# A change to a kernel

A Trainium2 kernel in raw Bass. Each change is traced through the code before it is run; then its result is given, and at the end why.

## The inputs

From the reference program:

~~~python
kernel_name = 'mk_gnn_preln_d4_gnn_r16_37f8c3'
~~~

The reference program's inputs, by name, type and shape:

~~~text
x: float32 [3125, 64]
src: int32 [103125]
dst: int32 [103125]
edge_attr_32: float32 [103125, 32]
edge_attr_64: float32 [103125, 64]
edge_weight: float32 [103125]
edge_weight_n2: float32 [103125]
L0_gnn_W: float32 [64, 64]
L0_gnn_b: float32 [64]
L0_gnn_deg_coeff: float32 [2]
L0_gnn_coeff_param: float32 [3]
L0_gnn_scale_param: float32 [1]
L1_gnn_We: float32 [32, 64]
L1_gnn_be: float32 [64]
L1_gnn_W1: float32 [64, 64]
L1_gnn_b1: float32 [64]
L1_gnn_W2: float32 [64, 64]
L1_gnn_b2: float32 [64]
L1_gnn_eps_gin: float32 []
L1_gnn_gamma: float32 [64]
L1_gnn_beta: float32 [64]
L2_gnn_node_ln_w: float32 [64]
L2_gnn_node_ln_b: float32 [64]
L2_gnn_node_W: float32 [32, 64]
L2_gnn_node_b: float32 [32]
L2_gnn_edge_ln_w: float32 [64]
L2_gnn_edge_ln_b: float32 [64]
L2_gnn_edge_W: float32 [32, 64]
L2_gnn_edge_b: float32 [32]
L2_gnn_red_ln_w: float32 [64]
L2_gnn_red_ln_b: float32 [64]
L2_gnn_red_W: float32 [64, 64]
L2_gnn_red_b: float32 [64]
L3_gnn_W_l: float32 [64, 384]
L3_gnn_W_r: float32 [64, 384]
L3_gnn_att: float32 [6, 64]
L3_gnn_bias: float32 [64]
~~~

## The kernel

This version passes the check below. Parts that the changes do not touch are left out, as marked.

~~~python
import numpy as np
from contextlib import ExitStack, contextmanager
import concourse.bass as bass
from concourse import mybir
F32 = mybir.dt.float32
I32 = mybir.dt.int32
F16 = mybir.dt.float16
BF16 = mybir.dt.bfloat16
ALU = mybir.AluOpType
ACT = mybir.ActivationFunctionType
AX = mybir.AxisListType.X
DVE = mybir.EngineType.DVE
SP = mybir.EngineType.SP
P = 128
N = 3125
E = 103125
D = 64
# ... lines 18 to 20 left out
TILES = BATCHES * B
# ... lines 22 to 26 left out
NB = -(-(N + P) // P)
NPAD = NB * P
HALVED = NB // 2
LOWER = HALVED * P
PB = 2 * B
NR = -(-N // 64) * 64
MID = NR // 2
QUARTER = MID // 2
LIFT = 4096.0
EXPONENT = 0x7F800000
LEAST = 0x00800000
H = 6
HP = H // 2
HALF = D // 2
# ... lines 41 to 47 left out
class Ctx:
# ... lines 49 to 52 left out
    def sb(self, name, shape, dtype=F32):
        return self.stack.enter_context(self.nc.sbuf_tensor(self.phase + name, shape, dtype))
    def ps(self, name, shape, dtype=F32):
        return self.stack.enter_context(self.nc.psum_tensor(self.phase + name, shape, dtype))
    def sem(self, name):
        self.used.append(self.nc.alloc_semaphore(self.phase + name))
        return self.used[-1]
    def sems(self, *names):
        return [self.sem(n) for n in names]
# ... lines 62 to 71 left out
class Chain:
    def __init__(self, engine, sem):
        self.engine, self.sem, self.count = engine, sem, 0
    def __call__(self, ins):
        self.count += 1
        ins.then_inc(self.sem, 1)
        self.engine.wait_ge(self.sem, self.count)
# ... lines 79 to 121 left out
def wait_past(engine, sem, value):
    if not isinstance(value, int) or value > 0:
        engine.wait_ge(sem, value)
def over(ap, n):
    return ap.unsqueeze(2).to_broadcast([ap.shape[0], ap.shape[1], n])
def rows_over(ap, n):
    return ap.unsqueeze(1).to_broadcast([ap.shape[0], n, ap.shape[1]])
def tiles3(ap, a=B):
    return ap.rearrange("p (a b) -> p a b", a=a)
def setup(nc, k, ins):
    with Ctx(nc, "setup_") as c:
        loaded, chain_s, pool_s, act_s, z_ready, soft_ready, done, x_loaded = c.sems(
            "params_loaded", "dve_step", "pool_step", "act_step",
# ... lines 135 to 140 stand in the diff
        run_i = c.sb("src_run_i", [P, TILES], I32)
        run_h = c.sb("src_run_h", [P, TILES], F16)
        half_h = c.sb("src_in_half", [P, TILES], F16)
        side_h = c.sb("src_side", [P, 2, TILES], F16)
        half_ready = c.sem("src_halves_ready")
# ... lines 146 to 150 left out
        Wlr, tmp = c.sb("Wlr", [P, H * D]), c.sb("tmp", [P, H * D])
        Watt = c.sb("Watt", [P, H])
        loads = [
# ... lines 154 to 162 left out
            (k.nlw[:, :], ins["nlw"]), (k.nlb[:, :], ins["nlb"]),
            (k.elw[:, :], ins["elw"]), (k.elb[:, :], ins["elb"]), (k.eW[:, :], ins["eWT"]),
            (k.rlw[:, :], ins["rlw"]), (k.rlb[:, :], ins["rlb"]),
            (k.rW[0:D, :], ins["rWT"]), (k.rW[D:D + 1, :], ins["rb"]),
            (Wlr[0:D, :], ins["Wl"]), (Wlr[D:P, :], ins["Wr"]),
        ]
        for j in range(HP):
# ... lines 170 to 176 stand in the diff
                sp.dma_start(k.x[:, :, :], ins["x"].rearrange("(p b) d -> p b d", p=P)).then_inc(x_loaded, 16)
# ... lines 178 to 184 stand in the diff
                    sp.dma_start(k.scores_d[:, n:n + 1].rearrange("h a b e -> h (a b) e"), zeros[:, :]
                                 ).then_inc(zero_stored, 16)
# ... lines 187 to 190 left out
                sp.dma_start(k.t_half.rearrange("n e -> (n e)").rearrange("(p e) -> p e", p=P), half_h[:, :]
                             ).then_inc(run_stored, 16)
# ... lines 193 to 200 stand in the diff
                step = Chain(pool, pool_s)
                exact = dict(allow_small_or_imprecise_dtypes=True)
# ... lines 203 to 214 stand in the diff
                act.wait_ge(act_s, 2)
                act.activation(zc[:, :], zb[:, :], ACT.Exp, scale=-1.0).then_inc(act_s, 1)
                act.activation(small[:, 2:3], small[:, 1:2], ACT.Exp, scale=-1.0).then_inc(act_s, 1)
                act.activation(k.coeff_e[:, :], k.coeff_d[:, :], ACT.Exp).then_inc(act_s, 1)
                act.wait_ge(act_s, 5)
                act.activation(zb[:, :], zc[:, :], ACT.Ln, bias=1.0).then_inc(soft_ready, 1)
                act.activation(small[:, 3:4], small[:, 2:3], ACT.Ln, bias=1.0).then_inc(soft_ready, 1)
            @block.vector
            def _(dve):
                step = Chain(dve, chain_s)
                dve.memset(k.We[:, :], 0.0).then_inc(blocks_ready, 1)
                dve.memset(k.be_col[D:P, :], 0.0)
                dve.memset(zeros[:, :], 0.0).then_inc(zero_ready, 1)
                dve.memset(k.eps[:, :], 1e-5)
# ... lines 229 to 238 stand in the diff
                step(dve.tensor_copy(dst_f[:, :], k.dst_i[:, :]))
# ... lines 240 to 250 stand in the diff
                                       ALU.subtract))
                dve.tensor_scalar(za[:, :], w2[:, :], k.deg_coeff[:, 0:1], k.deg_coeff[:, 1:2],
# ... lines 253 to 255 left out
                dve.tensor_scalar(side_h[:, 0, :], run_i[:, :], float(LOWER), None, ALU.is_lt).then_inc(half_ready, 1)
                dve.tensor_scalar(side_h[:, 1, :], run_i[:, :], float(LOWER), None, ALU.is_ge).then_inc(half_ready, 1)
# ... lines 258 to 263 stand in the diff
                step(dve.scalar_tensor_tensor(small[:, 5:6], small[:, 0:1], 0.0, small[:, 3:4],
                                              ALU.max, ALU.add))
                step(dve.tensor_reduce(small[:, 6:7], k.coeff_e[:, :], AX, ALU.add))
# ... lines 267 to 269 left out
                                       ALU.mult))
# ... lines 271 to 318 stand in the diff
    def __init__(self, c, k):
        self.k = k
        self.var_ready, self.std_ready = c.sems("variance_ready", "std_ready")
        self.stat = c.sb("stat", [P, 4, NB])
        self.n_dve = self.n_act = 0
    def centered(self, dve, step, out, in_, tmp):
        s = self.stat
        self.n_dve += 1
        step(dve.scalar_tensor_tensor(out, over(s[:, 0, :], D), -1.0 / D, in_, ALU.mult, ALU.add))
        step(dve.tensor_tensor(tmp, out, out, ALU.mult))
        dve.tensor_reduce(s[:, 1, :], tmp, AX, ALU.add).then_inc(self.var_ready, 1)
    def inverse(self, dve, step):
        dve.wait_ge(self.std_ready, self.n_dve)
        step(dve.reciprocal(self.stat[:, 3, :], self.stat[:, 2, :]))
    def dve(self, dve, step, out, in_, tmp, relu=False):
        s, k = self.stat, self.k
        self.n_dve += 1
        step(dve.tensor_reduce(s[:, 0, :], in_, AX, ALU.add))
        step(dve.scalar_tensor_tensor(out, over(s[:, 0, :], D), -1.0 / D, in_, ALU.mult, ALU.add))
        step(dve.tensor_tensor(tmp, out, out, ALU.mult))
        dve.tensor_reduce(s[:, 1, :], tmp, AX, ALU.add).then_inc(self.var_ready, 1)
        dve.wait_ge(self.std_ready, self.n_dve)
        step(dve.reciprocal(s[:, 3, :], s[:, 2, :]))
        if relu:
            step(dve.scalar_tensor_tensor(out, out, 0.0, over(s[:, 3, :], D), ALU.max, ALU.mult))
        else:
            step(dve.tensor_tensor(out, out, over(s[:, 3, :], D), ALU.mult))
    def act(self, act):
        self.n_act += 1
# ... lines 348 to 393 stand in the diff
            "dve_step", "hb_ready", "sums_in_psum", "table_stored")
        norm = Norm(c, k)
        agg = c.ps("sums_ps", [P, 2048])
        with nc.Block() as block:
            @block.tensor
            def _(pe):
                for b in range(NB):
                    last = pe.matmul(agg[:, b * D:(b + 1) * D], block_columns(k.sums_t[:, :], b),
                                     k.stacked[:, :], start=True, stop=True)
                last.then_inc(agg_ready, 1)
            @block.sync
            def _(sp):
                sp.wait_ge(hb_ready, 1)
                sp.dma_start(k.t_h.rearrange("(p b) d -> p b d", p=P), k.t1[:, :, :]).then_inc(stored, 16)
                sp.wait_ge(stored, 16)
            @block.scalar
            def _(act):
                norm.act(act)
            @block.vector
            def _(dve):
                step = Chain(dve, step_s)
                dve.wait_ge(agg_ready, 1)
                step(dve.scalar_tensor_tensor(k.t1[:, :, :], k.wh[:, :, 0:D], k.coeff_s[:, 2:3],
                                              tiles3(agg[:, 0:NB * D], NB), ALU.mult, ALU.add))
                step(dve.tensor_tensor(k.x[:, :, :], k.x[:, :, :], k.t1[:, :, :], ALU.add))
                norm.dve(dve, step, k.h[:, :, :], k.x[:, :, :], k.t1[:, :, :], relu=True)
                dve.tensor_tensor(k.t1[:, :, :], k.h[:, :, :], rows_over(k.be[:, :], NB),
                                  ALU.add).then_inc(hb_ready, 1)
def node2(nc, k, ga):
    with Ctx(nc, "node2_") as c:
        (step_s, hT_ready, gin_ready, ones_ready, m1_ready, r_ready, m2_ready, copied, leaky, h_ready, zT_ready,
         zTs_ready, n_ready, hn_ready, lT_ready, lTs_ready, e_ready, stored, cleared) = c.sems(
# ... lines 426 to 428 left out
        norm = Norm(c, k)
        ps = c.ps("node_ps", [P, 4096])
        chunks = [range(b, min(NB, b + 4)) for b in range(0, NB, 4)]
        banks = [range(b, min(NB, b + 8)) for b in range(0, NB, 8)]
        parts = [range(0, 12), range(12, NB)]
        def cols(blocks):
            return slice(blocks[0] * P, (blocks[-1] + 1) * P)
        def rows(blocks):
            return slice(blocks[0], blocks[-1] + 1)
        both = k.acc_both.rearrange("p (q b) -> p b q", b=NB)
        m2 = tiles3(ps[:, 0:NB * D], NB)
        with nc.Block() as block:
            @block.tensor
            def _(pe):
# ... lines 443 to 451 left out
                def first(g):
                    pe.wait_ge(gin_ready, g + 1)
                    pe.matmul(ps[0:D, cols(chunks[g])].rearrange("p (b q) -> p b q", q=P), k.W1[:, :],
                              both[:, rows(chunks[g]), :], start=True, stop=True).then_inc(m1_ready, 1)
# ... lines 456 to 468 left out
                pe.wait_ge(copied, len(banks))
                for blocks in chunks:
                    pe.wait_ge(h_ready, 1 if blocks[-1] in parts[0] else 2)
# ... lines 472 to 500 left out
            def _(act):
                def relu(g):
# ... lines 503 to 526 left out
            def _(dve):
# ... lines 528 to 530 left out
                own = ps[0:D, 0:NPAD].rearrange("p (b q) -> p b q", b=NB)
# ... lines 532 to 552 left out
                for part in parts:
                    at = k.h[:, rows(part), :]
# ... lines 555 to 560 left out
                for i, bank in enumerate(banks):
                    at = k.wh[:, rows(bank), 0:HALF]
# ... lines 563 to 578 left out
            def _(sp):
                for h in (0, 1):
                    ga.load(sp, 0, h, 0, 0)
                sp.wait_ge(hn_ready, 1)
                sp.dma_start(k.t_hn.rearrange("(p b) d -> p b d", p=P),
                             k.wh[:, :, 0:HALF]).then_inc(stored, 16)
                sp.wait_ge(stored, 16)
def node3(nc, k):
    with Ctx(nc, "node3_") as c:
        step_s, a_ready, h_ready, stored = c.sems("dve_step", "sums_in_psum", "h_ready", "table_stored")
        norm = Norm(c, k)
        deg = c.sb("deg", [P, 2, NB])
        ps = c.ps("node_ps", [P, 8, 512])
# ... lines 592 to 594 left out
            def _(pe):
                pe.wait_ge(step_s, 1)
                for b in range(NB):
                    o = b % PER * (D + 1)
                    last = pe.transpose(ps[:, b // PER, o:o + D + 1], block_columns(k.acc[0], b),
                                        k.ident[0:D + 1, 0:D + 1])
                last.then_inc(a_ready, 1)
            @block.scalar
            def _(act):
                norm.act(act)
# ... lines 605 to 620 left out
            def _(sp):
                sp.wait_ge(h_ready, 1)
                sp.dma_start(k.t_h3.rearrange("(p b) d -> p b d", p=P), k.h[:, :, :]).then_inc(stored, 16)
                sp.wait_ge(stored, 16)
def node4(nc, k, out):
    L = 1.0507009873554805
    A = 1.6732632423543772
    with Ctx(nc, "node4_") as c:
        step_s, one_summed, two_summed, oT_ready, copied, o_ready, m_ready, e_ready, x_ready, stored = c.sems(
            "dve_step", "summed_by_gpsimd", "summed_by_vector", "heads_t_in_psum", "heads_t_ready", "heads_in_psum", "negative_part_ready", "exp_ready", "x_ready", "out_stored")
        ps = c.ps("node_ps", [P, 4096])
        half = NPAD // 1024 * 512
        oT = k.accT2[0:D, 0:NPAD]
        def part(acc, j):
            return acc[:, j * NPAD:(j + 1) * NPAD]
        with nc.Block() as block:
            @block.gpsimd
            def _(pool):
                nc.gpsimd.tensor_tensor(part(k.accT, 1), part(k.accT, 1), part(k.accT2, 1),
                                        ALU.add).then_inc(one_summed, 1)
            @block.tensor
            def _(pe):
                for i, (j, ready, count) in enumerate([(0, two_summed, 1), (2, two_summed, 2), (1, one_summed, 1)]):
                    pe.wait_ge(ready, count)
                    for o in range(0, NPAD, 512):
                        w = min(512, NPAD - o)
                        last = pe.matmul(ps[0:D, o:o + w], k.Wl_h[:, j, :], part(k.accT, j)[:, o:o + w],
                                         start=(i == 0), stop=(i == HP - 1))
                last.then_inc(oT_ready, 1)
                pe.wait_ge(copied, 2)
                for b in range(NB):
                    last = pe.transpose(ps[:, b * D:(b + 1) * D], block_columns(oT, b), k.ident[0:D, 0:D])
                last.then_inc(o_ready, 1)
            @block.scalar
            def _(act):
                act.wait_ge(oT_ready, 1)
                act.activation(oT[:, 0:half], ps[0:D, 0:half], ACT.Copy).then_inc(copied, 1)
                act.wait_ge(m_ready, 1)
                act.activation(k.t2[:, :, :], k.h[:, :, :], ACT.Exp).then_inc(e_ready, 1)
# ... lines 660 to 677 left out
            def _(sp):
                full = N // NB
                sp.wait_ge(x_ready, 1)
                sp.dma_start(out[0:full * NB, :].rearrange("(p b) d -> p b d", b=NB),
                             k.x[0:full, :, :]).then_inc(stored, 16)
                sp.dma_start(out[full * NB:N, :].rearrange("(p b) d -> p b d", p=1),
                             k.x[full:full + 1, 0:N - full * NB, :]).then_inc(stored, 16)
                sp.wait_ge(stored, 32)
class Gather:
    def __init__(self, c, k, table, slot, free, buffers=4):
        self.k, self.table, self.slot, self.free, self.buffers = k, table, slot, free, buffers
        self.idx = [c.sb(f"gather_idx{b}", [P, B], I32) for b in range(4)]
        self.gate = c.sem("pool_gate")
        self.idx_loaded = [c.sem(f"idx_loaded{b}") for b in range(4)]
        self.gathered = [c.sem(f"gathered{b}") for b in range(4)]
# ... lines 693 to 699 left out
    def gather(self, nc, pool, t, h, q, m, kept=None):
# ... lines 701 to 707 left out
        pool.sem_inc(self.gate, 1)
# ... lines 709 to 730 left out
def onehot(dve, k, out, t, h, row):
    a = row.shape[1]
    own = k.dst_rel[:, bass.ds(t * 2 * B + h * B, B)].unsqueeze(2).unsqueeze(3)
    return dve.tensor_tensor(out.rearrange("p b (a w) -> p b a w", a=a), own.to_broadcast([P, B, a, P // a]),
                             row.unsqueeze(1).to_broadcast([P, B, a, P // a]), ALU.is_equal)
def edge0(nc, k):
# ... lines 737 to 742 left out
    with Ctx(nc, "edge0_") as c:
# ... lines 744 to 762 left out
        idx_loaded = [c.sem(f"idx_loaded{q}") for q in (0, 1)]
        gathered = [c.sem(f"gathered{q}") for q in (0, 1)]
        rows_loaded = [c.sem(f"rows_loaded{h}") for h in (0, 1)]
        win_loaded = [c.sem(f"window_loaded{q}") for q in (0, 1)]
        (oht_ready, wc_ready, wc_read, hi_ready, lo_ready, hot_v, hot_a, used_v, used_a, away_done,
         all_summed, copied) = c.sems(
# ... lines 769 to 771 left out
        (prod_done, dot_done, norms_done, col_done, floor_done, recip_done, sim_done, pos_done, neg_done,
         signed_done, size_done, mag_done, minus_done, lift_done, scale_done, part_done, split_done, v_done) = c.sems(
# ... lines 774 to 780 stand in the diff
            return ring_v[(NV * q + BY_DVE.index(j)) % RING_V]
        def slot_a(j):
            return ring_a[BY_ACT.index(j) % RING_A]
        with nc.Block() as block:
            @block.sync
            def _(sp):
                def body(t, q, m):
                    wait_past(sp, gathered[q], 16 * PB * m)
                    sp.dma_start(idx[q][:, :], k.src_t[:, bass.ds(t * PB, PB)]).then_inc(idx_loaded[q], 16)
                    for h in (0, 1):
                        wait_past(sp, oht_ready, 2 * t + h - 1)
                        sp.dma_start(drow[h][:, :], k.dst_row[bass.ds(2 * t + h, 1), :].to_broadcast([P, ROWS])
                                     ).then_inc(rows_loaded[h], 16)
                    wait_past(sp, wc_ready, 3 * t - 3)
                    for h in (0, 1):
                        for j, base in enumerate(window_starts(nc, k, SP, t, h)):
                            sp.dma_start(win[q][:, h * B + j, :], k.t_wh[bass.ds(base, P), :]
                                         ).then_inc(win_loaded[q], 16)
# ... lines 799 to 805 stand in the diff
                    wait_past(pool, norms_done, t - 1)
                    pool.sem_inc(gate, 1)
                    for j in range(tiles_of(t)):
                        nc.gpsimd.indirect_dma_start(
                            g[q][:, j, :], None, k.t_wh[:, :],
                            bass.IndirectOffsetOnAxis(ap=idx[q][:, j:j + 1], axis=0)).then_inc(gathered[q], 16)
                by_parity(pool, body)
            @block.tensor
            def _(pe):
                def expand(t, q, m, part):
# ... lines 816 to 818 left out
                    wait_past(pe, wc_read, 3 * t + part)
# ... lines 820 to 853 left out
            def _(act):
                def rows(t, q, part):
                    a, b = PARTS[part]
                    act.wait_ge(wc_ready, 3 * t + part + 1)
                    wait_past(act, v_done, t - 1)
                    act.activation(wcs[q][:, a:b, :], parts_of(b - a), ACT.Copy).then_inc(wc_read, 1)
# ... lines 860 to 874 left out
                def body(t, q, m):
                    for a in (1, 2, 3):
                        if more(t, 2):
                            rows(t + 2, q, a - 1)
                        if BY_ACT[a] < tiles_of(t):
                            one(t, q, a)
                    if more(t, 1):
# ... lines 882 to 888 stand in the diff
            def _(dve):
                def spread(t, h):
                    dve.wait_ge(rows_loaded[h], 16 * (t + 1))
                    wait_past(dve, wc_ready, 3 * t - 1 + h)
                    dve.tensor_tensor(tiles3(oht[h][:, :]), tiles3(drow[h][:, :]),
                                      over(k.win_node[:, bass.ds(t * PB + h * B, B)], P),
                                      ALU.is_equal).then_inc(oht_ready, 1)
                def one(t, q, j):
# ... lines 897 to 899 left out
                    dve.tensor_scalar(slot_v(q, j)[:, :], k.node_row[:, :], col[q][:, j:j + 1],
                                      mag[q][:, j:j + 1], ALU.is_equal, ALU.mult).then_inc(hot_v, 1)
# ... lines 902 to 906 left out
                def dots(t, q):
                    dve.wait_ge(prod_done, t + 1)
                    dve.tensor_reduce(s[:, 0, :], prod, AX, ALU.add).then_inc(dot_done, 1)
                def both_norms(t, q):
# ... lines 911 to 913 left out
                    src = k.src_f[:, bass.ds(t * PB, PB)]
                    dve.tensor_scalar(s[:, 11, :], src, 0.0, float(MID), ALU.is_ge, ALU.mult).then_inc(part_done, 1)
# ... lines 916 to 928 left out
                def by_sign(t):
                    cols = bass.ds(t * PB, PB)
# ... lines 931 to 956 left out
                def split(t):
                    src = k.src_f[:, bass.ds(t * PB, PB)]
# ... lines 959 to 997 left out
                def body(t, q, m):
# ... lines 999 to 1039 left out
                    if more(t, 1):
                        weighted(n, o)
                        high(n, o)
# ... lines 1043 to 1049 stand in the diff
def run_marks(dve, k, ids, src, loop, turn, counts_t, carry_t, carry, ps, step, loaded, ready, turned, carry_ready, carried):
    own, T = ids[:, 1:TILES + 1], TILES
    step(dve.memset(turn[:, :, :], 0.0))
    step(dve.memset(carry_t[:, :], 0.0))
    dve.wait_ge(loaded, 48)
    step(dve.tensor_tensor(k.keeps[:, :], own, ids[:, 0:T], ALU.is_equal))
# ... lines 1056 to 1065 left out
    for i, (before, behind) in enumerate([(k.before, k.behind), (k.kept_before, k.kept_behind)]):
# ... lines 1067 to 1080 left out
def edge1(nc, k):
    RING = 13
    PART = [(NB * p // GROUP, NB * (p + 1) // GROUP) for p in range(GROUP)]
    with Ctx(nc, "edge1_") as c:
# ... lines 1085 to 1093 left out
        high_ready = c.sem("high_halves_ready")
# ... lines 1095 to 1098 left out
        row_ready = c.sem("columns_in_psum")
        ids = c.sb("dst_seq", [P, TILES + 2], I32)
        src = c.sb("src_seq", [P, TILES], I32)
# ... lines 1102 to 1107 left out
        marks_step, seq_loaded, marks_ready, marks_turned, count_ready, count_turned = c.sems(
            "marks_step", "sequences_loaded", "marks_ready", "marks_in_psum", "counts_carry_ready", "counts_carry_in_psum")
        idx_loaded = [c.sem(f"idx_loaded{p}") for p in range(TAKEN)]
        gathered = [c.sem(f"gathered{p}") for p in range(TAKEN)]
        ea_loaded = [c.sem(f"edge_attr_loaded{p}") for p in range(GROUP)]
        srcb_loaded = [c.sem(f"src_loaded{v}") for v in (0, 1)]
        added = [c.sem(f"added{j}") for j in range(B)]
        (oh_ready, m_ready, msg_ready, sums_ready, hot_ready, hot_used, rowsT_ready, prepared,
         gate) = c.sems(
            "onehot_ready", "msg_in_psum", "msg_ready", "sums_in_psum", "onehot_src_ready",
            "onehot_src_used", "src_rows_t_ready", "buffers_prepared", "pool_gate")
        with nc.Block() as block:
# ... lines 1120 to 1229 left out
            def _(act):
                def relu(gi, v, p):
# ... lines 1232 to 1308 left out
def edge2(nc, k, cat, ga, catTp_ready):
    with Ctx(nc, "edge2_") as c:
# ... lines 1311 to 1315 left out
        st = c.sb("stat", [P, 6, B])
# ... lines 1317 to 1331 left out
        row_ready = c.sem("columns_in_psum")
# ... lines 1333 to 1350 left out
        row, ec, rc = fixed[:, 0:P].unsqueeze(1), fixed[:, P:P + HALF], fixed[:, 2 * P:2 * P + D]
        with nc.Block() as block:
# ... lines 1353 to 1386 left out
            def _(pool):
                ga.loop(nc, pool, begun=True)
# ... lines 1389 to 1505 left out
            def _(dve):
# ... lines 1507 to 1543 left out
                def take(m, a):
# ... lines 1545 to 1549 left out
                    cols = slice(a * 512, (a + 1) * 512)
# ... lines 1551 to 1621 left out
def edge3a(nc, k):
    with Ctx(nc, "edge3a_") as c:
# ... lines 1624 to 1635 left out
        rows_ready = [c.sem(f"rows_loaded{h}") for h in (0, 1)]
        win_ready = [c.sem(f"window_loaded{h}") for h in (0, 1)]
        kept = [c.sem(f"rows_kept{b}") for b in range(4)]
        stored = [c.sem(f"scores_stored{h}") for h in (0, 1)]
# ... lines 1640 to 1645 left out
        with nc.Block() as block:
# ... lines 1647 to 1702 left out
            def _(pool):
                ga.loop(nc, pool, kept)
            @block.tensor
            def _(pe):
# ... lines 1707 to 1709 left out
                def turn(n, h, tt, q, m):
# ... lines 1711 to 1715 left out
                    for j in range(B):
                        cols = slice(j * P, (j + 1) * P)
# ... lines 1718 to 1833 left out
def softmax(nc, k):
# ... lines 1835 to 1837 left out
    with Ctx(nc, "softmax_") as c:
# ... lines 1839 to 1846 left out
        loaded, cleared, ahead, back, ends_ready, ends_turned, endsT_ready, carryT_ready, carry_turned, carry_ready = c.sems(
            "scores_loaded", "tables_cleared", "scanned_ahead", "scanned_back", "ends_ready", "ends_t_in_psum",
            "ends_t_ready", "carry_t_ready", "carry_in_psum", "carry_ready")
        from_before, from_behind, m_ready, p_ready, counted, total_ready, log_ready, inverted, a_ready, stored = c.sems(
# ... lines 1851 to 1854 left out
            def _(sp):
                runs = k.scores_d.rearrange("h n b e -> h (n b e)").rearrange("h (q e) -> q h e", q=Q)
                sp.dma_start(sc[EARLY_ROWS:Q, :, :], runs[EARLY_ROWS:Q, :, :]).then_inc(loaded, 16)
                for h in range(H):
                    sp.wait_ge(a_ready, h + 1)
                    sp.dma_start(runs[:, h, :], mx[:, h, :]).then_inc(stored, 16)
                sp.wait_ge(stored, 16 * H)
            @block.gpsimd
            def _(pool):
                nc.gpsimd.memset(k.accT2[:, :], 0.0)
            @block.tensor
            def _(pe):
                for i in range(4):
                    pe.wait_ge(ends_ready, i + 1)
                    pe.matmul(ends_ps[i % 2][0:SIDES2, 0:Q], ends[i][:, :], k.ident[:, :], start=True,
                              stop=True).then_inc(ends_turned, 1)
                    pe.wait_ge(carryT_ready, i + 1)
                    pe.matmul(carry_ps[i % 2][0:Q, 0:SIDES2], carryT[i][:, :], k.ident[0:SIDES2, 0:SIDES2], start=True,
                              stop=True).then_inc(carry_turned, 1)
# ... lines 1874 to 1984 left out
def edge3b(nc, k):
    POOL_T, ACT_T = range(0, 5), range(5, 8)
    with Ctx(nc, "edge3b_") as c:
# ... lines 1988 to 1995 left out
        row_ready = c.sem("columns_in_psum")
# ... lines 1997 to 2004 left out
        def weigh(engine, h, tiles):
            a, b = tiles[0], tiles[-1] + 1
            rows = st[h][:, a:b, :].unsqueeze(2).to_broadcast([P, b - a, H, D])
            weights = al[h][:, :, a:b].rearrange("p h b -> p b h").unsqueeze(3).to_broadcast([P, b - a, H, D])
            return engine.tensor_tensor(hp[h][:, a:b, :, :], rows, weights, ALU.mult)
        with nc.Block() as block:
            @block.sync
            def _(sp):
                def body(t, last):
                    for h in (0, 1):
# ... lines 2015 to 2017 left out
                        at = bass.ds(2 * t + h, 1)
# ... lines 2019 to 2027 left out
            def _(pool):
                pool.sem_inc(hp_pool, 2)
                def body(t, last):
                    for h in (0, 1):
                        if empty(last, h):
                            continue
                        n = 2 * t + h + 1
                        pool.wait_ge(st_ready[h], 16 * (t + 1))
                        pool.wait_ge(summed[B - 1], n)
                        pool.wait_ge(al_ready, n)
                        weigh(nc.gpsimd, h, POOL_T).then_inc(hp_pool, 1)
                pairs(pool, body)
# ... lines 2040 to 2115 left out
def build(nc, ins, out):
    k = Kept()
    dram = lambda name, shape: nc.dram_tensor(name, shape, F32).ap()
    k.t_wh = dram("table_wh", (NPAD, WH))
# ... lines 2120 to 2130 left out
    with Ctx(nc) as c:
        k.x = c.sb("x", [P, NB, D])
        k.h = c.sb("h", [P, NB, D])
        k.t1 = c.sb("t1", [P, NB, D])
        k.wh = c.sb("wh", [P, NB, WH])
# ... lines 2136 to 2143 left out
        k.ident = c.sb("ident", [P, P])
        k.row0 = c.sb("row0", [P, P])
        k.stacked = c.sb("stacked", [P, D])
        k.col0 = c.sb("col0", [P, 1])
# ... lines 2148 to 2151 left out
        k.center = c.sb("center", [D, D])
        k.W0 = c.sb("W0", [D + 1, D])
        widths = [2, 3, 1, 1, D, HALF, D, D, D, D, H * D]
        k.vectors = c.sb("vectors", [P, sum(widths)])
        (k.deg_coeff, k.coeff, k.scale, k.eps_gin, k.be, k.eb, k.gamma, k.beta, k.rb, k.bias3, k.att_row) = (
            k.vectors[:, sum(widths[:i]):sum(widths[:i + 1])] for i in range(len(widths)))
# ... lines 2158 to 2161 left out
        k.We = c.sb("We", [P, 4 * D])
# ... lines 2163 to 2165 left out
        k.nW = c.sb("nW", [D + 1, HALF])
        k.nlw = c.sb("nlw", [D, 1])
        k.nlb = c.sb("nlb", [D, 1])
        k.nWw = c.sb("nWw", [D, HALF])
        k.nWc = c.sb("nWc", [D, HALF])
        k.nc = c.sb("nc", [P, HALF])
        k.nlb_col = c.sb("nlb_col", [D + 1, P])
        k.elw = c.sb("elw", [D, 1])
        k.elb = c.sb("elb", [D, 1])
        k.eW = c.sb("eW", [D, HALF])
        k.rlw = c.sb("rlw", [D, 1])
        k.rlb = c.sb("rlb", [D, 1])
        k.rW = c.sb("rW", [D + 1, D])
        k.Wz = c.sb("Wz", [P, H * ZH])
        k.att_z = c.sb("att_z", [P, H * ZH])
        k.Wl_h = c.sb("Wl_h", [P, HP, D])
        k.eWw = c.sb("eWw", [D, HALF])
        k.rWw = c.sb("rWw", [D, D])
        k.eR = c.sb("eR", [P, HALF + D])
        k.rR = c.sb("rR", [P, 2 * D])
        k.ec = c.sb("ec", [P, HALF])
        k.rc = c.sb("rc", [P, D])
        k.elb_col = c.sb("elb_col", [D, P])
        k.rlb_col = c.sb("rlb_col", [D, P])
        with Ctx(nc, "layer0_") as layer:
            k.node_row = layer.sb("node_row", [P, MID], F16)
# ... lines 2192 to 2198 stand in the diff
            k.accT = layers.sb("accT", [P, HP * NPAD])
            k.hT = k.accT[0:D + 1, NPAD:2 * NPAD]
            k.acc_both = k.accT[:, 0:NPAD]
            k.acc = [k.accT[0:D + 1, 0:NPAD], k.accT[0:D + 1, 2 * NPAD:3 * NPAD]]
            k.t2 = k.accT[:, 2 * NPAD:2 * NPAD + NB * D].rearrange("p (b d) -> p b d", b=NB)
# ... lines 2204 to 2209 left out
            with Ctx(nc, "table2_") as shared:
                cat = [shared.sb(f"cat{b}", [P, B // 2, 2, D]) for b in range(4)]
                turned = shared.sem("cat_t_in_psum")
# ... lines 2213 to 2222 left out
def kernel(x, src, dst, edge_attr_32, edge_attr_64, edge_weight, edge_weight_n2, L0_gnn_W, L0_gnn_b,
# ... lines 2224 to 2230 left out
    def padded(a, rows, fill=0):
# ... lines 2232 to 2278 left out
    ins = {name[3:]: nc.dram_tensor(name, a.shape, mybir.dt.from_np(a.dtype), kind="ExternalInput").ap()
# ... lines 2280 to 2283 left out
~~~

## The check

Each version is built for the chip and then run in the instruction-level simulator with its race detector on. The run must end, and the outputs must be finite and agree with the reference within bounds. A version can fail by a data race, a semaphore race, a deadlock, NaN or inf, wrong values, a read of memory that it has not written, or a refusal by the build. The simulator fills memory that was never written with NaN and refuses most reads of bytes that still belong to an earlier tile.

## Change 1, to the kernel above

~~~diff
--- before.py
+++ after.py
@@ -135,6 +135,21 @@
             "softplus_arg_ready", "softplus_parts_ready", "fold_in_psum", "x_loaded")
         zero_ready, zero_stored, run_ready, run_stored, blocks_ready = c.sems(
             "zeros_ready", "zeros_stored", "src_numbers_ready", "src_numbers_stored", "blocks_cleared")
+        hT_ready, hTs_ready, wh_ready, wh_copied, nsq_ready, nrm_ready, table_stored, h_ready, ident_ready, folds_ready, cleared, rows_ready = c.sems(
+            "hT_in_psum", "hT_ready", "wh_in_psum", "wh_copied", "norm_square_ready", "norm_ready", "table_stored",
+            "h_ready", "ident_ready", "fold_factors_ready", "sums_cleared",
+            "node_row_ready")
+        nsq = c.sb("nsq", [P, NB])
+        hT = c.sb("h_t", [D + 1, NPAD])
+        ps = c.ps("node_ps", [P, 7 * 512])
+        fold = c.ps("fold_ps", [P, 512])
+        chunks = [range(b, min(NB, b + 4)) for b in range(0, NB, 4)]
+        banks = [range(b, min(NB, b + 8)) for b in range(0, NB, 8)]
+        wh_ps = tiles3(ps[:, 0:NB * D], NB)
+        def cols(blocks):
+            return slice(blocks[0] * P, (blocks[-1] + 1) * P)
+        def rows(blocks):
+            return slice(blocks[0], blocks[-1] + 1)
         zeros = c.sb("zeros", [H * B, P])
         w2 = c.sb("deg_v", [P, TILES])
         norm = Norm(c, k)
@@ -170,7 +185,7 @@
             for o in range(2):
                 loads.append((k.Wl_h[o * D:(o + 1) * D, j, :],
                               ins["Wl"][:, (2 * j + o) * D:(2 * j + o + 1) * D]))
-        blocks = [(k.We[32 * a:32 * a + 32, a * D:(a + 1) * D], ins["We"]) for a in range(4)]
+        blocks_of_We = [(k.We[32 * a:32 * a + 32, a * D:(a + 1) * D], ins["We"]) for a in range(4)]
         with nc.Block() as block:
             @block.sync
             def _(sp):
@@ -178,7 +193,7 @@
                 for dst, src in loads[9:]:
                     sp.dma_start(dst, src).then_inc(loaded, 16)
                 sp.wait_ge(blocks_ready, 1)
-                for dst, src in blocks:
+                for dst, src in blocks_of_We:
                     sp.dma_start(dst, src).then_inc(loaded, 16)
                 sp.wait_ge(zero_ready, 1)
                 for n in range(USED, BATCHES):
@@ -193,8 +208,11 @@
                 for i in (0, 1):
                     sp.dma_start(k.t_side[i].rearrange("n e -> (n e)").rearrange("(p e) -> p e", p=P), side_h[:, i, :]
                                  ).then_inc(run_stored, 16)
+                sp.wait_ge(nrm_ready, 1)
+                sp.dma_start(k.t_wh.rearrange("(p b) d -> p b d", p=P), k.wh[:, :, :]).then_inc(table_stored, 16)
+                sp.wait_ge(table_stored, 16)
                 sp.wait_ge(run_stored, 64)
-                sp.wait_ge(loaded, 16 * (len(loads) + len(blocks)))
+                sp.wait_ge(loaded, 16 * (len(loads) + len(blocks_of_We)))
                 sp.wait_ge(zero_stored, 16 * (BATCHES - USED))
             @block.gpsimd
             def _(pool):
@@ -203,12 +221,52 @@
                 pool.iota(k.row0[:, :], pattern=[[1, P]], base=0, channel_multiplier=0, **exact)
                 step(pool.iota(k.col0[:, :], pattern=[[0, 1]], base=0, channel_multiplier=1, **exact))
                 pool.iota(k.node_col[:, :], pattern=[[1, NB]], base=-MID, channel_multiplier=NB, **exact)
-                pool.iota(k.node_row[:, :], pattern=[[1, MID]], base=-QUARTER, channel_multiplier=0, **exact)
+                pool.iota(k.node_row[:, :], pattern=[[1, MID]], base=-QUARTER, channel_multiplier=0, **exact).then_inc(rows_ready, 1)
+                pool.wait_ge(rows_ready, 1)
+                nc.gpsimd.memset(hT[D:D + 1, :], 1.0).then_inc(cleared, 1)
+                pool.wait_ge(cleared, 1)
+                nc.gpsimd.memset(k.sums_t[:, :], 0.0).then_inc(cleared, 1)
+                pool.wait_ge(cleared, 2)
+            @block.tensor
+            def _(pe):
+                pe.wait_ge(ident_ready, 1)
+                for g, blocks in enumerate(chunks):
+                    pe.wait_ge(h_ready, 1 if blocks[-1] < NB // 2 else 2)
+                    for b in blocks:
+                        last = pe.transpose(ps[0:D, b * P:(b + 1) * P], k.h[:, b, :], k.ident[:, :])
+                    last.then_inc(hT_ready, 1)
+                pe.wait_ge(cleared, 1)
+                pe.wait_ge(loaded, 16 * (len(loads) + len(blocks_of_We)))
+                for g, blocks in enumerate(chunks):
+                    pe.wait_ge(hTs_ready, g + 1)
+                    for b in blocks:
+                        last = pe.matmul(ps[:, b * D:(b + 1) * D], hT[:, b * P:(b + 1) * P], k.W0[:, :],
+                                         start=True, stop=True)
+                    if g % 2 or g == len(chunks) - 1:
+                        last.then_inc(wh_ready, 1)
+                pe.wait_ge(folds_ready, 1)
+                for o in (0, D):
+                    pe.matmul(fold[o:o + D, 0:HALF], k.center[:, :], k.eWw[:, :], start=True, stop=True)
+                    pe.matmul(fold[o:o + D, 64:64 + D], k.center[:, :], k.rWw[:, :], start=True, stop=True)
+                pe.matmul(fold[0:D, 256:256 + HALF], k.center[:, :], k.nWw[:, :], start=True, stop=True)
+                pe.matmul(fold[:, 320:320 + HALF], k.nlb_col[:, :], k.nW[:, :], start=True, stop=True)
+                pe.matmul(fold[:, 128:128 + HALF], k.elb_col[:, :], k.eW[:, :],
+                          start=True, stop=True)
+                pe.matmul(fold[:, 192:192 + D], k.rlb_col[:, :], k.rW[0:D, :],
+                          start=True, stop=True).then_inc(done, 1)
             @block.scalar
             def _(act):
                 for dst, src in loads[:9]:
                     act.dma_start(dst, src).then_inc(loaded, 16)
                 norm.act(act)
+                for g, blocks in enumerate(chunks):
+                    act.wait_ge(hT_ready, g + 1)
+                    act.activation(hT[0:D, cols(blocks)], ps[0:D, cols(blocks)], ACT.Copy).then_inc(hTs_ready, 1)
+                for i, bank in enumerate(banks):
+                    act.wait_ge(wh_ready, i + 1)
+                    act.activation(k.wh[:, rows(bank), 0:D], wh_ps[:, rows(bank), :], ACT.Copy).then_inc(wh_copied, 1)
+                act.wait_ge(nsq_ready, 1)
+                act.activation(k.wh[:, :, D], nsq[:, :], ACT.Sqrt).then_inc(nrm_ready, 1)
                 act.wait_ge(z_ready, 1)
                 act.activation(zb[:, :], za[:, :], ACT.Abs).then_inc(act_s, 1)
                 act.activation(small[:, 1:2], small[:, 0:1], ACT.Abs).then_inc(act_s, 1)
@@ -229,10 +287,22 @@
                 dve.memset(k.tiny[:, :], 1e-30)
                 dve.memset(k.nothing[:, :], 0.0)
                 step(dve.memset(k.coeff_s[:, :], 0.0))
+                dve.wait_ge(pool_s, 1)
+                step(dve.tensor_tensor(k.ident[:, :], k.row0[:, :],
+                                       k.col0[:, :].to_broadcast([P, P]), ALU.is_equal))
+                dve.sem_inc(ident_ready, 1)
+                step(dve.tensor_scalar(k.center[:, :], k.ident[0:D, 0:D], -1.0 / D, None, ALU.add))
+                step(dve.tensor_tensor(k.stacked[:, :], k.ident[:, 0:D], k.ident[:, D:P], ALU.add))
+                step(dve.tensor_scalar(k.stacked[:, :], k.stacked[:, :], 1.0 / LIFT, None, ALU.mult))
                 dve.wait_ge(x_loaded, 16)
-                norm.dve(dve, step, k.h[:, :, :], k.x[:, :, :], k.t1[:, :, :], relu=True)
-                dve.wait_ge(loaded, 16 * (len(loads) + len(blocks)))
-                dve.wait_ge(pool_s, 1)
+                step(dve.tensor_reduce(norm.stat[:, 0, :], k.x[:, :, :], AX, ALU.add))
+                norm.centered(dve, step, k.h[:, :, :], k.x[:, :, :], k.t1[:, :, :])
+                norm.inverse(dve, step)
+                for part in (slice(0, NB // 2), slice(NB // 2, NB)):
+                    at = k.h[:, part, :]
+                    dve.scalar_tensor_tensor(at, at, 0.0, over(norm.stat[:, 3, part], D), ALU.max,
+                                             ALU.mult).then_inc(h_ready, 1)
+                dve.wait_ge(loaded, 16 * (len(loads) + len(blocks_of_We)))
                 step(dve.tensor_copy(k.src_f[:, :], k.src_i[:, :]))
                 dve.tensor_scalar(run_h[:, :], run_i[:, :], float(-MID), None, ALU.add).then_inc(run_ready, 1)
                 step(dve.tensor_scalar(k.be_col[0:D, :], k.be_col[0:D, :], LIFT, None, ALU.mult))
@@ -240,11 +310,6 @@
                 step(dve.tensor_copy(zc[:, :], base_i[:, :]))
                 step(dve.tensor_tensor(k.dst_rel[:, :], dst_f[:, :], zc[:, :], ALU.subtract))
                 step(dve.tensor_scalar(k.win_node[:, :], zc[:, :], k.col0[:, :], None, ALU.add))
-                step(dve.tensor_tensor(k.ident[:, :], k.row0[:, :],
-                                       k.col0[:, :].to_broadcast([P, P]), ALU.is_equal))
-                step(dve.tensor_scalar(k.center[:, :], k.ident[0:D, 0:D], -1.0 / D, None, ALU.add))
-                step(dve.tensor_tensor(k.stacked[:, :], k.ident[:, 0:D], k.ident[:, D:P], ALU.add))
-                step(dve.tensor_scalar(k.stacked[:, :], k.stacked[:, :], 1.0 / LIFT, None, ALU.mult))
                 step(dve.tensor_copy(small[:, 0:1], k.scale[:, :]))
                 step(dve.tensor_reduce(small[:, 4:5], k.coeff[:, :], AX, ALU.max))
                 step(dve.tensor_scalar(k.coeff_d[:, :], k.coeff[:, :], small[:, 4:5], None,
@@ -258,6 +323,41 @@
                 dve.wait_ge(half_ready, 2)
                 dve.scalar_tensor_tensor(half_h[:, :], side_h[:, 1, :], -float(LOWER), run_i[:, :], ALU.mult,
                                          ALU.add).then_inc(half_ready, 1)
+                step(dve.tensor_scalar(k.eWw[:, :], k.eW[:, :], k.elw[:, :], None, ALU.mult))
+                step(dve.tensor_scalar(k.rWw[:, :], k.rW[0:D, :], k.rlw[:, :], None, ALU.mult))
+                step(dve.tensor_scalar(k.nWw[:, :], k.nW[0:D, :], k.nlw[:, :], None, ALU.mult))
+                step(dve.memset(k.nlb_col[D:D + 1, :], 1.0))
+                step(dve.tensor_copy(k.nlb_col[0:D, :], k.nlb[:, 0:1].to_broadcast([D, P])))
+                step(dve.tensor_copy(k.elb_col[:, :], k.elb[:, 0:1].to_broadcast([D, P])))
+                step(dve.tensor_copy(k.rlb_col[:, :], k.rlb[:, 0:1].to_broadcast([D, P])))
+                dve.sem_inc(folds_ready, 1)
+                for i, bank in enumerate(banks):
+                    at = k.wh[:, rows(bank), 0:D]
+                    dve.wait_ge(wh_copied, i + 1)
+                    step(dve.tensor_tensor(k.t1[:, rows(bank), :], at, at, ALU.mult))
+                    last = dve.tensor_reduce(nsq[:, rows(bank)], k.t1[:, rows(bank), :], AX, ALU.add)
+                last.then_inc(nsq_ready, 1)
+                Wz = k.Wz[:, :].rearrange("p (h f) -> p h f", h=H)
+                att = k.att_z[:, :].rearrange("p (h f) -> p h f", h=H)
+                step(dve.tensor_tensor(tmp[:, :], Wlr[:, :], k.att_row[:, :], ALU.mult))
+                step(dve.tensor_reduce(Watt[:, :], tiles3(tmp[:, :], H), AX, ALU.add))
+                step(dve.tensor_copy(Wz[:, :, 0:D], tiles3(Wlr[:, :], H)))
+                step(dve.tensor_scalar(Wz[:, :, D], Watt[:, :], 0.2, None, ALU.mult))
+                step(dve.tensor_scalar(Wz[:, :, D + 1], Watt[:, :], -0.2, None, ALU.mult))
+                step(dve.tensor_scalar(att[:, :, 0:D], tiles3(k.att_row[:, :], H), 0.8, None, ALU.mult))
+                step(dve.memset(att[:, :, D], 1.0))
+                step(dve.memset(att[:, :, D + 1], -1.0))
+                dve.wait_ge(done, 1)
+                dve.tensor_copy(k.eR[:, 0:HALF], fold[:, 0:HALF])
+                dve.tensor_copy(k.rR[:, 0:D], fold[:, 64:64 + D])
+                dve.tensor_copy(k.nWc[:, :], fold[0:D, 256:256 + HALF])
+                dve.tensor_copy(k.nc[:, :], fold[:, 320:320 + HALF])
+                for o in (0, D):
+                    own = k.ident[o:o + D, o:o + D]
+                    dve.tensor_scalar(k.eR[o:o + D, HALF:HALF + D], own, -1.0 / D, None, ALU.add)
+                    dve.tensor_scalar(k.rR[o:o + D, D:2 * D], own, -1.0 / D, None, ALU.add)
+                dve.tensor_tensor(k.ec[:, :], fold[:, 128:128 + HALF], k.eb[:, :], ALU.add)
+                dve.tensor_tensor(k.rc[:, :], fold[:, 192:192 + D], k.rb[:, :], ALU.add)
                 dve.wait_ge(soft_ready, 2)
                 step(dve.scalar_tensor_tensor(zb[:, :], za[:, :], 0.0, zb[:, :], ALU.max, ALU.add))
                 step(dve.tensor_tensor(w1[:, :], w1[:, :], zb[:, :], ALU.mult))
@@ -271,48 +371,6 @@
                 step(dve.tensor_scalar(k.w_pos[:, :], w1[:, :], k.coeff_s[:, 0:1], None, ALU.mult))
                 step(dve.tensor_scalar(k.w_neg[:, :], w1[:, :], k.coeff_s[:, 1:2], None, ALU.mult))
                 step(dve.tensor_scalar(k.src_f[:, :], k.src_f[:, :], float(-MID), None, ALU.add))
-                step(dve.tensor_scalar(k.eWw[:, :], k.eW[:, :], k.elw[:, :], None, ALU.mult))
-                step(dve.tensor_scalar(k.rWw[:, :], k.rW[0:D, :], k.rlw[:, :], None, ALU.mult))
-                step(dve.tensor_scalar(k.nWw[:, :], k.nW[0:D, :], k.nlw[:, :], None, ALU.mult))
-                step(dve.memset(k.nlb_col[D:D + 1, :], 1.0))
-                step(dve.tensor_copy(k.nlb_col[0:D, :], k.nlb[:, 0:1].to_broadcast([D, P])))
-                step(dve.tensor_copy(k.elb_col[:, :], k.elb[:, 0:1].to_broadcast([D, P])))
-                step(dve.tensor_copy(k.rlb_col[:, :], k.rlb[:, 0:1].to_broadcast([D, P])))
-                Wz = k.Wz[:, :].rearrange("p (h f) -> p h f", h=H)
-                att = k.att_z[:, :].rearrange("p (h f) -> p h f", h=H)
-                step(dve.tensor_tensor(tmp[:, :], Wlr[:, :], k.att_row[:, :], ALU.mult))
-                step(dve.tensor_reduce(Watt[:, :], tiles3(tmp[:, :], H), AX, ALU.add))
-                step(dve.tensor_copy(Wz[:, :, 0:D], tiles3(Wlr[:, :], H)))
-                step(dve.tensor_scalar(Wz[:, :, D], Watt[:, :], 0.2, None, ALU.mult))
-                step(dve.tensor_scalar(Wz[:, :, D + 1], Watt[:, :], -0.2, None, ALU.mult))
-                step(dve.tensor_scalar(att[:, :, 0:D], tiles3(k.att_row[:, :], H), 0.8, None, ALU.mult))
-                step(dve.memset(att[:, :, D], 1.0))
-                step(dve.memset(att[:, :, D + 1], -1.0))
-        with nc.psum_tensor("fold", [P, 512], F32) as fold, nc.Block() as block:
-            @block.tensor
-            def _(pe):
-                for o in (0, D):
-                    pe.matmul(fold[o:o + D, 0:HALF], k.center[:, :], k.eWw[:, :], start=True, stop=True)
-                    pe.matmul(fold[o:o + D, 64:64 + D], k.center[:, :], k.rWw[:, :], start=True, stop=True)
-                pe.matmul(fold[0:D, 256:256 + HALF], k.center[:, :], k.nWw[:, :], start=True, stop=True)
-                pe.matmul(fold[:, 320:320 + HALF], k.nlb_col[:, :], k.nW[:, :], start=True, stop=True)
-                pe.matmul(fold[:, 128:128 + HALF], k.elb_col[:, :], k.eW[:, :],
-                          start=True, stop=True)
-                pe.matmul(fold[:, 192:192 + D], k.rlb_col[:, :], k.rW[0:D, :],
-                          start=True, stop=True).then_inc(done, 1)
-            @block.vector
-            def _(dve):
-                dve.wait_ge(done, 1)
-                dve.tensor_copy(k.eR[:, 0:HALF], fold[:, 0:HALF])
-                dve.tensor_copy(k.rR[:, 0:D], fold[:, 64:64 + D])
-                dve.tensor_copy(k.nWc[:, :], fold[0:D, 256:256 + HALF])
-                dve.tensor_copy(k.nc[:, :], fold[:, 320:320 + HALF])
-                for o in (0, D):
-                    own = k.ident[o:o + D, o:o + D]
-                    dve.tensor_scalar(k.eR[o:o + D, HALF:HALF + D], own, -1.0 / D, None, ALU.add)
-                    dve.tensor_scalar(k.rR[o:o + D, D:2 * D], own, -1.0 / D, None, ALU.add)
-                dve.tensor_tensor(k.ec[:, :], fold[:, 128:128 + HALF], k.eb[:, :], ALU.add)
-                dve.tensor_tensor(k.rc[:, :], fold[:, 192:192 + D], k.rb[:, :], ALU.add)
 def block_columns(ap, b):
     return ap.rearrange("p (q b) -> p b q", b=NB)[:, b, :]
 class Norm:
@@ -348,46 +406,6 @@
         act.wait_ge(self.var_ready, self.n_act)
         act.activation(self.stat[:, 2, :], self.stat[:, 1, :], ACT.Sqrt, bias=self.k.eps[:, :],
                        scale=1.0 / D).then_inc(self.std_ready, 1)
-def transposed(pe, k, ps, src):
-    for b in range(NB):
-        last = pe.transpose(ps[0:D, b * P:(b + 1) * P], src[:, b, :], k.ident[:, :])
-    return last
-def node0(nc, k):
-    with Ctx(nc, "node0_") as c:
-        step_s, hT_ready, hTs_ready, wh_ready, nsq_ready, nrm_ready, row_ready, stored = c.sems(
-            "dve_step", "hT_in_psum", "hT_ready", "wh_in_psum", "norm_square_ready",
-            "norm_ready", "rows_ready", "table_stored")
-        nsq = c.sb("nsq", [P, NB])
-        hT = c.sb("h_t", [D + 1, NPAD])
-        ps = c.ps("node_ps", [P, 4096])
-        with nc.Block() as block:
-            @block.scalar
-            def _(act):
-                act.wait_ge(nsq_ready, 1)
-                act.activation(k.wh[:, :, D], nsq[:, :], ACT.Sqrt).then_inc(nrm_ready, 1)
-            @block.vector
-            def _(dve):
-                step = Chain(dve, step_s)
-                step(dve.memset(hT[D:D + 1, :], 1.0))
-                dve.wait_ge(hT_ready, 1)
-                dve.tensor_copy(hT[0:D, :], ps[0:D, 0:NPAD]).then_inc(hTs_ready, 1)
-                dve.wait_ge(wh_ready, 1)
-                step(dve.tensor_copy(k.wh[:, :, 0:D], tiles3(ps[:, 0:NB * D], NB)))
-                step(dve.tensor_tensor(k.t1[:, :, :], k.wh[:, :, 0:D], k.wh[:, :, 0:D], ALU.mult))
-                dve.tensor_reduce(nsq[:, :], k.t1[:, :, :], AX, ALU.add).then_inc(nsq_ready, 1)
-            @block.tensor
-            def _(pe):
-                transposed(pe, k, ps, k.h).then_inc(hT_ready, 1)
-                pe.wait_ge(hTs_ready, 1)
-                for b in range(NB):
-                    last = pe.matmul(ps[:, b * D:(b + 1) * D], hT[:, b * P:(b + 1) * P],
-                                     k.W0[:, :], start=True, stop=True)
-                last.then_inc(wh_ready, 1)
-            @block.sync
-            def _(sp):
-                sp.wait_ge(nrm_ready, 1)
-                sp.dma_start(k.t_wh.rearrange("(p b) d -> p b d", p=P), k.wh[:, :, :]).then_inc(stored, 16)
-                sp.wait_ge(stored, 16)
 def node1(nc, k):
     with Ctx(nc, "node1_") as c:
         step_s, hb_ready, agg_ready, stored = c.sems(
@@ -774,7 +792,7 @@
             "prod_done", "dot_done", "norms_done", "col_done", "floor_done", "recip_done", "sim_done",
             "pos_done", "neg_done", "signed_done", "size_done", "mag_done", "minus_magnitude_done",
             "lift_done", "scale_done", "upper_half_done", "scale_split", "v_done")
-        gate, cleared = c.sems("pool_gate", "sums_cleared")
+        gate = c.sem("pool_gate")
         def parts_of(n):
             return wc_ps[:, 0:n * WH].rearrange("p (b d) -> p b d", d=WH)
         def slot_v(q, j):
@@ -799,7 +817,6 @@
                 by_parity(sp, body)
             @block.gpsimd
             def _(pool):
-                nc.gpsimd.memset(k.sums_t[:, :], 0.0).then_inc(cleared, 1)
                 def body(t, q, m):
                     pool.wait_ge(idx_loaded[q], 16 * (m + 1))
                     wait_past(pool, prod_done, t - 1)
@@ -882,7 +899,6 @@
                         one(t + 1, 1 - q, 0)
                 by_parity(act, body)
                 act.wait_ge(all_summed, 1)
-                act.wait_ge(cleared, 1)
                 act.activation(k.sums_t[0:D, 0:MID], acc[0:D, :, :].rearrange("p a b -> p (a b)")[:, 0:MID],
                                ACT.Copy).then_inc(copied, 1)
             @block.vector
@@ -1043,7 +1059,6 @@
                         low(n, o)
                 by_parity(dve, body)
                 dve.wait_ge(all_summed, 1)
-                dve.wait_ge(cleared, 1)
                 dve.wait_ge(copied, 1)
                 dve.tensor_copy(k.sums_t[D:P, MID:NR], acc[D:P, :, :].rearrange("p a b -> p (a b)")[:, 0:MID]
                                 ).then_inc(copied, 1)
@@ -2192,7 +2207,6 @@
             k.nothing = layer.sb("nothing", [P, P], F16)
             k.sums_t = layer.sb("sums_t", [P, NPAD])
             setup(nc, k, ins)
-            node0(nc, k)
             edge0(nc, k)
             node1(nc, k)
         with Ctx(nc, "layers_") as layers:
~~~

### Trace

1. Hunks in order.
   - Twelve semaphores, `nsq` [P, NB], `hT` [D+1, NPAD], PSUM `ps` [P, 3584] and `fold` [P, 512], and helpers `chunks`, `banks`, `wh_ps`, `cols`, `rows` join `setup`.
   - `blocks` becomes `blocks_of_We` (four hunks). SP gains a wait on `nrm_ready` and the `t_wh` store.
   - Pool gains `rows_ready`, a memset of `hT[D:D+1, :]` and one of `k.sums_t`, both on `cleared`.
   - PE gets a stream in the first block: transposes, W0 matmuls, fold matmuls.
   - ACT gets the `hT` copies, `wh` copies and norm Sqrt after `norm.act`.
   - DVE: `ident`, `center` and `stacked` move before the norm, the norm is split, and the folds, squares, `Wz` and fold evacuation move before `soft_ready`.
   - The second block of `setup`, `transposed` and `node0` go.
   - `edge0` loses the Pool memset, `cleared` and its two waits. `build` drops `node0`.

2. Sizes. N + P = 3253, so NB = 26 and NPAD = 3328. `ps` is 7 banks and `fold` is 1, 8 in all. The removed `node_ps` of 4096 columns took all eight inside the same layer, so nothing outer holds a bank. The transposes reach column 3328 of 3584, and `wh_ps` covers 1664. `hT` adds 13312 bytes and `nsq` 104 beside the setup scratch. The total cannot be formed, as TILES and several allocations are left out; the arrays visible (x, h, t1 at 6656 each, sums_t at 13312, a few per-edge arrays) do not point near 208 KiB.

3. Names. A local `blocks` in the PE loops would once have clashed with the We list; the rename covers every printed use. Each engine body binds `blocks`, `bank`, `part` and `last` as its own locals. Whether an omitted line still calls `transposed` is not shown.

4. Pool. `step(pool.iota(k.col0...))` gives `pool_s` = 1 after `row0` and `col0`. `node_row` raises `rows_ready` and is waited for. The memset of `hT` covers partition 64 alone, and `cleared` goes to 1; after the wait, `sums_t` takes it to 2 and Pool waits again. The destinations are SBUF, which Pool may write. Can `pe.wait_ge(cleared, 1)` be met by the wrong increment? No: the second memset is issued only after `pool.wait_ge(cleared, 1)`.

5. `ident`. It reads `row0` and `col0` after `dve.wait_ge(pool_s, 1)`, now moved ahead of it. Is the bare `dve.sem_inc(ident_ready, 1)` safe, given that a sequencer increment is no completion signal? The preceding `step(...)` waits for the compare itself, so the write has landed. `center` and `stacked` read `ident` after the same wait. `win_node` still reads `col0` later.

6. Split norm. The row sum is stepped; `centered` steps the subtraction and square, then raises `var_ready`; its `n_dve` becomes 1. `inverse` waits for `std_ready` 1 and steps the reciprocal into `stat[:, 3]`. The two ReLU products write blocks 0-12 and 13-25 of `k.h` and raise `h_ready` to 1 and 2. VectorE is strict FIFO, as the Trainium skill's PSUM page states, and both increments are attached to the engine instructions. `k.eps` is set before the stepped `coeff_s` memset. ACT reads it after `var_ready`, so that read is covered.

7. Transposes. Chunks are 0-3, 4-7, 8-11, 12-15, 16-19, 20-23, 24-25. The last blocks of the first three are 3, 7 and 11, below 13, so they wait for 1. Chunk 12-15 needs both halves and ends in 15, so it waits for 2; so do the rest. `hT_ready` reaches 7. A full chunk is 4 × 128 = 512 columns, exactly one bank. ACT copying chunk 0 reads bank 0 while PE writes bank 1 or later, so no pair shares a bank.

8. W0 matmuls overwrite `ps`. Could one hit a bank that ACT is still reading?
   - g = 0 writes columns 0-255, bank 0, after `hTs_ready` 1; ACT is in bank 1 or later.
   - g = 2 writes 512-767, bank 1, after 3 copies, while ACT's `hT` copies are in bank 3 or later.
   - g = 6 writes 1536-1663, bank 3, after all 7.

   The written bank g // 2 is always among those already copied, so `pe.wait_ge(hTs_ready, g + 1)` closes it. All transposes precede all matmuls in the PE stream, so no transpose lands on a product. Row D of `hT` is covered by `cleared` ≥ 1, and `k.W0` by the full `loaded` count.

9. `wh_ready` is raised at g = 1, 3, 5 and 6, four times. `banks` are 0-7, 8-15, 16-23 and 24-25, also four. At i = 0 ACT reads bank 0 while PE may write bank 1 onwards; at i = 3 it reads bank 3 after the last matmul. After g = 1 bank 0 is not written again, and after g = 3 bank 1 is not. The count `i + 1` therefore always means a finished bank.

10. Squares. DVE waits `wh_copied` i+1, steps the square into `k.t1[:, rows(bank), :]`, and reduces into disjoint columns of `nsq`. Only the fourth reduce raises `nsq_ready`; do the first three count as done? DVE is FIFO, and each later stepped product was issued after them, so the last completion follows theirs. The earlier reader of `t1`, the variance reduce, completed before `var_ready`, which `std_ready` depends on. ACT then writes column D of `wh`, disjoint from columns 0:D read by DVE. SP stores after `nrm_ready`, itself after every `wh` copy on ACT, and waits for 16. Any column of `wh` beyond D, should WH exceed 65, was not written by `node0` either.

11. Folds. The factors `eWw`, `rWw`, `nWw`, `nlb_col`, `elb_col` and `rlb_col` are each stepped before `dve.sem_inc(folds_ready, 1)`. PE waits for it, and `k.nW`, `k.eW` and `k.rW` are covered by its `loaded` wait. Several matmuls with `start=True` share the fold bank: the PSUM page says that this clears bits, not data, and each group is one matmul, so earlier columns survive. DVE reads `fold` only after `done`, raised by the last matmul. ACT does not touch that bank. Each evacuation has at most one PSUM tensor input.

12. Is there a cycle?
    - SP issues all its loads after waiting only for DVE's early memset; its later waits concern stores and the full `loaded` count.
    - DVE passes the norm with ACT's `norm.act`, then waits for `loaded`, then raises `folds_ready`.
    - PE needs `ident_ready`, `h_ready`, `cleared`, `loaded` and ACT's copies to reach `wh_ready`; it needs nothing from the squares.
    - DVE's `wh_copied` waits need ACT, which is past `norm.act` and waits for PE only. ACT's `nsq_ready` comes from DVE before DVE waits for `done` or `soft_ready`.
    - PE raises `done` after `folds_ready`, already given. ACT goes on to `z_ready`, which DVE raises before `soft_ready`.

    An ACT dependency in the omitted DVE lines before the squares would change this; the printed act-produced values (`zb`, `coeff_e`, `small[:, 3:4]`) are read only after `soft_ready`.

13. New overlap with the softplus. While ACT works on `za`, `zb`, `zc`, `small` and `coeff_e`, the moved DVE lines write `tmp`, `Watt`, `Wz`, `att`, `eR`, `rR`, `nWc`, `nc`, `ec` and `rc`. None is shared. `tmp` and `Wlr` have no ACT reader.

14. Semaphore endings. Full counts are waited for: `h_ready` 2, `hT_ready` 7, `hTs_ready` 7, `wh_ready` 4, `wh_copied` 4, `cleared` 2, and 1 for `rows_ready`, `ident_ready`, `folds_ready`, `nsq_ready`, `nrm_ready` and `done`; `table_stored` reaches 16. None is left pending for a clear at exit.

15. `edge0` without the memset. `k.sums_t` is allocated before `setup`, and Pool waits for `cleared` 2 inside the block. Both quadrant copies in `edge0` come in a later block, so the zeroing cannot overwrite sums. The printed waits on `cleared` are all removed with the name.

16. Weighing. No printed line gives a fault. The riskiest access is the W0 matmul into PSUM still holding transposes, closed by `pe.wait_ge(hTs_ready, g + 1)`. What remains is in omitted lines: a leftover call of `transposed`, or a space limit. The forecast is a pass.

Verdict before the run: it passes the check (chance of passing: 88 in 100).

### Result

The version passed the check. It also gave the right result on a Trainium2 chip.

## Why change 1 passed

A near version failed with a data race:

~~~text
RaceCondition: Serialization hazard (Pool instruction with Q7 core 4 writing SBUF partitions 64-79 then Pool instruction with Q7 core 0 writing SBUF partitions 64-79): the earlier instruction is Pool instruction #9 and engine Pool is only synchronized with Pool instructions through #7 when the current instruction issues; two Q7 cores both reading, or both writing, the same 16 SBUF partitions at the same time can corrupt data and hang the Pool engine (seen on trn2 hardware). Make the Pool engine wait for the earlier instruction's completion before it issues the current one.
Earlier instruction:
[cut]
~~~

From that version to this one:

~~~diff
--- before.py
+++ after.py
@@ -136,7 +136,8 @@
         zero_ready, zero_stored, run_ready, run_stored, blocks_ready = c.sems(
             "zeros_ready", "zeros_stored", "src_numbers_ready", "src_numbers_stored", "blocks_cleared")
-        hT_ready, hTs_ready, wh_ready, wh_copied, nsq_ready, nrm_ready, table_stored, h_ready, ident_ready, folds_ready, cleared = c.sems(
+        hT_ready, hTs_ready, wh_ready, wh_copied, nsq_ready, nrm_ready, table_stored, h_ready, ident_ready, folds_ready, cleared, rows_ready = c.sems(
             "hT_in_psum", "hT_ready", "wh_in_psum", "wh_copied", "norm_square_ready", "norm_ready", "table_stored",
-            "h_ready", "ident_ready", "fold_factors_ready", "sums_cleared")
+            "h_ready", "ident_ready", "fold_factors_ready", "sums_cleared",
+            "node_row_ready")
         nsq = c.sb("nsq", [P, NB])
         hT = c.sb("h_t", [D + 1, NPAD])
@@ -221,6 +222,8 @@
                 step(pool.iota(k.col0[:, :], pattern=[[0, 1]], base=0, channel_multiplier=1, **exact))
                 pool.iota(k.node_col[:, :], pattern=[[1, NB]], base=-MID, channel_multiplier=NB, **exact)
-                pool.iota(k.node_row[:, :], pattern=[[1, MID]], base=-QUARTER, channel_multiplier=0, **exact)
+                pool.iota(k.node_row[:, :], pattern=[[1, MID]], base=-QUARTER, channel_multiplier=0, **exact).then_inc(rows_ready, 1)
+                pool.wait_ge(rows_ready, 1)
                 nc.gpsimd.memset(hT[D:D + 1, :], 1.0).then_inc(cleared, 1)
+                pool.wait_ge(cleared, 1)
                 nc.gpsimd.memset(k.sums_t[:, :], 0.0).then_inc(cleared, 1)
                 pool.wait_ge(cleared, 2)
~~~

The easiest place to break is the Pool stream. `nc.gpsimd.memset(hT[D:D + 1, :], 1.0)` starts at partition 64, and by the settled rule the Q7 cores are counted from the operand's start, so core 0 writes there. The preceding iota into `k.node_row[:, :]` starts at partition 0, so its core 4 writes partitions 64-79. Completion on Pool does not hold back the next Pool instruction, as the Trainium skill's GPSIMD page states.

Two added lines order the pair: `.then_inc(rows_ready, 1)` on the iota and `pool.wait_ge(rows_ready, 1)` before the memset. The near version had neither. Its message names core 4 writing partitions 64-79, then core 0 writing the same, with Pool synchronized only through #7. That fits the stepped `col0` iota followed by `node_col`, `node_row` (#9) and the `hT` memset; the numbering is likely, since the message is cut.

The wait `pool.wait_ge(cleared, 1)` does the same for the opposite pair, `hT` by core 0 and then `k.sums_t[:, :]` by core 4. The near version lacked this wait too, but its message names only the first pair, so the opposite pair was not run without its wait on its own. The deciding rule, no two Q7 cores both reading, or both writing, the same 16 partitions without Pool waiting for the earlier instruction's completion, comes from the message.

The trace in hindsight. The forecast was right, but the central risk was not closed for its reason. Step 4 lists `rows_ready` and the wait between the two memsets, yet tests only whether a wrong increment could meet PE's wait; it never counts the Q7 cores of a memset that starts at partition 64. Step 16 calls the W0 matmul into `ps` "The riskiest access"; the near version's failing pair is the `node_row` iota and the `hT` memset on Pool.

Steps 7 to 12 recount correctly: seven chunks, four banks, counts 7 and 4. The pass settles the doubts left on omitted lines: the space total, a leftover call of `transposed`, and an ACT dependency in unseen DVE lines.

To carry over. When a Pool instruction whose operand starts at a partition other than 0 is placed beside Pool instructions that start at 0, count the Q7 cores from each operand's start and check for a completion wait on both sides.
